# A change to a kernel

A Trainium2 kernel in Tile for eight cores. Each change is traced through the code before it is run; then its result is given, and at the end why.

## The inputs

From the reference program:

~~~python
kernel_name = 'mk_seq_preln_d1_jaxref_r8_7a6895'
_drawn_inputs = setup_float32
def setup_float32(seed: int=0):
    np.random.seed(seed)
    _w = jnp.asarray
    def _L0_attn_setup():
        import jax, jax.numpy as jnp
        import numpy as np
        HEAD_SIZE = 64
        key = jax.random.key(0)
        ks = jax.random.split(key, 5)
        B, N, D, H, E, O = (2, 256, 128, 16, HEAD_SIZE, 128)
        return {'query': jax.random.normal(ks[0], (B, N, D), dtype=jnp.float32), 'Wq': jax.random.normal(ks[1], (H, D, E), dtype=jnp.float32) / np.sqrt(D), 'Wk': jax.random.normal(ks[2], (H, D, E), dtype=jnp.float32) / np.sqrt(D), 'Wv': jax.random.normal(ks[3], (H, D, E), dtype=jnp.float32) / np.sqrt(D), 'Wp': jax.random.normal(ks[4], (H * E, O), dtype=jnp.float32) / np.sqrt(H * E), 'bp': jnp.zeros((O,), dtype=jnp.float32)}
    _L0_attn_in = _L0_attn_setup()
    def _L0_ffn_setup():
        import jax, jax.numpy as jnp
        import numpy as np
        EPS = 1e-06
        N_EXPERTS = 8
        def _rms_norm(x, scale, eps=EPS):
            mean_sq = jnp.mean(x.astype(jnp.float32) ** 2, axis=-1, keepdims=True)
            s = scale.astype(jnp.float32) * jax.lax.rsqrt(mean_sq + eps)
            return x * s.astype(x.dtype)
        def _dist2(x, y):
            nx = jnp.sum(x ** 2, axis=-1)[..., :, None]
            ny = jnp.sum(y ** 2, axis=-1)[..., None, :]
            return nx + ny - 2.0 * (x @ y.T)
        key = jax.random.key(0)
        ks = jax.random.split(key, 5)
        dim, hidden, E = (128, 256, N_EXPERTS)
        x = jax.random.normal(ks[0], (4, 256, dim), dtype=jnp.float32)
        scale = jnp.ones((dim,), dtype=jnp.float32)
        centroids = jax.random.normal(ks[1], (E, dim), dtype=jnp.float32)
        up_w = jax.random.normal(ks[2], (E, dim, hidden * 2), dtype=jnp.float32) * dim ** (-0.5)
        down_w = jax.random.normal(ks[3], (E, hidden, dim), dtype=jnp.float32) * hidden ** (-0.5)
        return {'x': x, 'scale': scale, 'centroids': centroids, 'up_w': up_w, 'down_w': down_w}
    _L0_ffn_in = _L0_ffn_setup()
    _d = {'L0_attn_query': _L0_attn_in['query'], 'L0_attn_Wq': _L0_attn_in['Wq'], 'L0_attn_Wk': _L0_attn_in['Wk'], 'L0_attn_Wv': _L0_attn_in['Wv'], 'L0_attn_Wp': _L0_attn_in['Wp'], 'L0_attn_bp': _L0_attn_in['bp'], 'L0_ffn_scale': _L0_ffn_in['scale'], 'L0_ffn_centroids': _L0_ffn_in['centroids'], 'L0_ffn_up_w': _L0_ffn_in['up_w'], 'L0_ffn_down_w': _L0_ffn_in['down_w']}
    _x0 = _d['L0_attn_query']
    _d['L0_attn_query'] = jax.random.normal(jax.random.fold_in(jax.random.key(0), 1), (8, 512, 128), dtype=_x0.dtype)
    del _x0
    return _d
def setup_float32(seed=0):
    import zlib
    import numpy as np
    out = dict(_drawn_inputs(seed))
    spreads = {'L0_attn_bp': (0.0, 0.1), 'L0_ffn_scale': (1.0, 0.2)}
    factors = {}
    for name, (base, spread) in spreads.items():
        noise = np.random.default_rng([zlib.crc32(name.encode()), seed]).standard_normal(out[name].shape)
        drawn = base * np.exp(spread * noise) if base else spread * noise
        out[name] = jnp.asarray(drawn.astype(out[name].dtype))
    for name, factor in factors.items():
        out[name] = (out[name] * factor).astype(out[name].dtype)
    return out
def setup_inputs():
    return {k: jnp.asarray(v).astype(jnp.bfloat16) for k, v in setup_float32(0).items()}
~~~

## The kernel

This version passes the check below.

~~~python
import concourse.bass as bass
import concourse.tile as tile
from concourse import mybir
from concourse.masks import make_identity
from concourse.kernels.custom_comms.mesh import tile_mesh_allgather_device
F32 = mybir.dt.float32
BF16 = mybir.dt.bfloat16
I32 = mybir.dt.int32
U32 = mybir.dt.uint32
ALU = mybir.AluOpType
ACT = mybir.ActivationFunctionType
AX = mybir.AxisListType
PSUM = bass.MemoryType.PSUM
N, D, H, E, NE, HID = 512, 128, 16, 64, 8, 256
NC = N // 128
GATHERS = ((0, 1), (2, 3))
ETYPE = mybir.EngineType
KRMS = (1.0 + 1e-6) ** -0.5
def input_shard_spec():
    return {"L0_attn_query": (("core_a", "core_b", "hbm"), None, None)}
def kernel(tc, ins, outs):
    nc = tc.nc
    out = outs[0]
    with (
        tc.tile_pool(name="const", bufs=1) as cp,
        tc.tile_pool(name="work", bufs=2) as wp,
        tc.tile_pool(name="ps_s", bufs=2, space=PSUM) as ps_s,
        tc.tile_pool(name="ps_m", bufs=4, space=PSUM) as ps_m,
    ):
        x_sb = cp.tile([128, NC, D], BF16, name="x_sb")
        wq = cp.tile([128, H, E], BF16, name="wq")
        wk = cp.tile([128, H, E], BF16, name="wk")
        wv = cp.tile([128, H, E], BF16, name="wv")
        wpj = cp.tile([128, 8, 128], BF16, name="wpj")
        bp = cp.tile([128, 128], BF16, name="bp")
        scl = cp.tile([128, 1], BF16, name="scl")
        cen = cp.tile([NE, 128], BF16, name="cen")
        upw = cp.tile([128, NE, 2 * HID], BF16, name="upw")
        dnw = cp.tile([128, 2, NE, 128], BF16, name="dnw")
        nc.sync.dma_start(out=x_sb[:], in_=ins["L0_attn_query"][0].rearrange("(p c) d -> p c d", c=NC))
        nc.scalar.dma_start(out=wq[:], in_=ins["L0_attn_Wq"].rearrange("h d e -> d h e"))
        nc.sync.dma_start(out=wk[:], in_=ins["L0_attn_Wk"].rearrange("h d e -> d h e"))
        nc.sync.dma_start(out=wv[:], in_=ins["L0_attn_Wv"].rearrange("h d e -> d h e"))
        nc.sync.dma_start(out=bp[:], in_=ins["L0_attn_bp"][:].unsqueeze(0).to_broadcast([128, 128]))
        nc.sync.dma_start(out=scl[:], in_=ins["L0_ffn_scale"][:].unsqueeze(1))
        nc.sync.dma_start(out=cen[:], in_=ins["L0_ffn_centroids"][:, :])
        wp_v = ins["L0_attn_Wp"].rearrange("(e c hl) o -> hl e c o", e=E, hl=2)
        for hl in range(2):
            nc.sync.dma_start(out=wpj[hl * 64:(hl + 1) * 64], in_=wp_v[hl])
        nc.sync.dma_start(out=upw[:], in_=ins["L0_ffn_up_w"].rearrange("e d h -> d e h"))
        for k in range(2):
            nc.sync.dma_start(out=dnw[:, k],
                              in_=ins["L0_ffn_down_w"][:, k * 128:(k + 1) * 128, :].rearrange("e p d -> p e d"))
        zer = cp.tile([128, 512], BF16, name="zer")
        nc.gpsimd.memset(zer[:], 0.0)
        ident = cp.tile([128, 128], BF16, name="ident")
        make_identity(nc, ident[:])
        eps5 = cp.tile([128, 1], F32, name="eps5")
        nc.gpsimd.memset(eps5[:], 1e-5)
        scr = cp.tile([128, 1], F32, name="scr")
        mhalf = cp.tile([128, 8], F32, name="mhalf")
        nc.gpsimd.memset(mhalf[:], -0.5)
        vv = cp.tile([128, NC, H, E + 1], BF16, name="vv")
        identf = cp.tile([128, 128], F32, name="identf")
        iota8 = cp.tile([128, 8], U32, name="iota8")
        ones_f = cp.tile([128, 128], F32, name="ones_f")
        xb = cp.tile([128, NC, D], F32, name="xb")
        def warm(n, pool=ps_m):
            pw = pool.tile([128, 512], F32, name="m" if pool is ps_m else "s")
            for _ in range(n):
                nc.tensor.matmul(pw[:], zer[:, 0:128], zer[:], start=True, stop=True)
        mv = cp.tile([128, NC, 2], F32, name="mv")
        rstd = cp.tile([128, NC], F32, name="rstd")
        ve = cp.tile([128, NC], F32, name="ve")
        xn = cp.tile([128, NC, D], BF16, name="xn")
        xnT = cp.tile([128, N], BF16, name="xnT")
        def ln1():
            warm(12)
            pt = ps_m.tile([128, N], BF16, name="m")
            nc.scalar.activation(scr[:], eps5[:], ACT.Sqrt)
            sts = [wp.tile([128, 6], F32, name=f"st{c}", bufs=1) for c in range(NC)]
            for c in range(NC):
                nc.vector.bn_stats(sts[c][:], x_sb[:, c, :])
                if c:
                    nc.vector.bn_aggr(mv[:, c - 1, :], sts[c - 1][:])
            nc.vector.bn_aggr(mv[:, 3, :], sts[3][:])
            nc.scalar.activation(ve[:], mv[:, :, 1], ACT.Sqrt, bias=eps5[:])
            nc.scalar.activation(scr[:], ve[:, 0:1], ACT.Exp, scale=0.0)
            nc.vector.reciprocal(rstd[:], ve[:])
            for c in range(NC):
                nc.vector.tensor_scalar(xn[:, c, :], x_sb[:, c, :], mv[:, c, 0:1], rstd[:, c:c + 1],
                                        ALU.subtract, ALU.mult)
                nc.tensor.transpose(pt[:, c * 128:(c + 1) * 128], xn[:, c, :], ident[:])
            nc.vector.tensor_copy(xnT[:], pt[:])
            warm(2)
        def pool_consts():
            nc.gpsimd.memset(vv[:, :, :, E:E + 1], 1.0)
            make_identity(nc, identf[:])
            nc.gpsimd.iota(iota8[:], pattern=[[1, 8]], base=0, channel_multiplier=0)
            nc.gpsimd.memset(ones_f[:], 1.0)
            for c in range(NC):
                nc.gpsimd.tensor_tensor(xb[:, c, :], x_sb[:, c, :], bp[:], ALU.add)
        qT = cp.tile([128, 8, N], BF16, name="qT")
        kT = cp.tile([128, 8, N], BF16, name="kT")
        def qproj(p):
            pq = ps_m.tile([128, 512], F32, name="m")
            nc.tensor.matmul(pq[:], wq[:, 2 * p:2 * p + 2, :].rearrange("p h e -> p (h e)"), xnT[:],
                             start=True, stop=True)
            nc.vector.tensor_copy(qT[:, p, :], pq[:])
        def kproj(p):
            pk = ps_m.tile([128, 512], F32, name="m")
            nc.tensor.matmul(pk[:], wk[:, 2 * p:2 * p + 2, :].rearrange("p h e -> p (h e)"), xnT[:],
                             start=True, stop=True)
            nc.scalar.copy(kT[:, p, :], pk[:])
        def vproj(g, c):
            wvf = wv[:].rearrange("p h e -> p (h e)")
            pv = ps_m.tile([128, 512], F32, name="m")
            nc.tensor.matmul(pv[:], xnT[:, c * 128:(c + 1) * 128], wvf[:, g * 512:(g + 1) * 512],
                             start=True, stop=True)
            nc.vector.tensor_copy(vv[:, c, g * 8:(g + 1) * 8, 0:E], pv[:].rearrange("p (h e) -> p h e", e=E))
        sclf = cp.tile([128, 1], F32, name="sclf")
        cT = cp.tile([128, NE], F32, name="cT")
        rows = cp.tile([128, 2, NE], F32, name="rows")
        def router_consts():
            cenf = cp.tile([NE, 128], F32, name="cenf")
            nc.vector.tensor_copy(cenf[:], cen[:])
            nc.vector.tensor_scalar(sclf[:], scl[:], KRMS, None, ALU.mult)
            pc = ps_m.tile([128, 512], F32, name="m")
            nc.tensor.transpose(pc[:, 0:NE], cenf[:], identf[0:NE, 0:NE])
            cc = cp.tile([128, 2, NE], F32, name="cc")
            nc.vector.tensor_scalar(cT[:], pc[:, 0:NE], sclf[:], -2.0, ALU.mult, ALU.mult)
            nc.vector.tensor_copy(cc[:, 0, :], cT[:])
            nc.vector.tensor_copy(cc[:, 1, :], pc[:, 0:NE])
            nc.vector.tensor_tensor(cc[:, 1, :], cc[:, 1, :], cc[:, 1, :], ALU.mult)
            yield
            pc2 = ps_m.tile([128, 512], F32, name="m")
            nc.tensor.matmul(pc2[:, 0:2 * NE], ones_f[:], cc[:].rearrange("p a e -> p (a e)"), start=True, stop=True)
            nc.vector.tensor_copy(rows[:].rearrange("p a e -> p (a e)"), pc2[:, 0:2 * NE])
        def scores(c, p):
            pp = wp.tile([128, 2, 4, 128], BF16, name="pp", bufs=4)
            s = ps_s.tile([128, 2, 4, 128], F32, name="s")
            for m in range(4):
                for hl in range(2):
                    r = slice(hl * 64, hl * 64 + 64)
                    nc.tensor.matmul(s[:, hl, m, :], kT[r, p, m * 128:(m + 1) * 128],
                                     qT[r, p, c * 128:(c + 1) * 128], start=True, stop=True)
            nc.scalar.activation(pp[:], s[:], ACT.Exp, scale=0.125)
            return pp
        def av(p, pp, o):
            for hl in range(2):
                for m in range(4):
                    nc.tensor.matmul(o[:, hl, :], pp[:, hl, m, :], vv[:, m, 2 * p + hl, :],
                                     start=(m == 0), stop=(m == 3))
        rcs = cp.tile([128, NC * H // 4, 4], F32, name="rcs")
        def ffn(ci, oT, mine, tail):
            px = ps_m.tile([128, 512], F32, name="m")
            for k in range(8):
                nc.tensor.matmul(px[:, 0:128], oT[:, k, :], wpj[:, k, :], start=(k == 0), stop=(k == 7))
            x1 = wp.tile([128, 128], F32, name="x1")
            x1T = wp.tile([128, 128], F32, name="x1T")
            st = wp.tile([128, 6], F32, name="st")
            mv2 = wp.tile([128, 2], F32, name="mv2")
            ve2 = wp.tile([128, 1], F32, name="ve2")
            ve3 = wp.tile([128, 1], F32, name="ve3")
            ra = wp.tile([128, 1], F32, name="ra")
            rb = wp.tile([128, 1], F32, name="rb")
            nc.vector.tensor_tensor(x1[:], px[:, 0:128], xb[:, ci, :], ALU.add)
            ph = ps_m.tile([128, 512], F32, name="m")
            nc.vector.bn_stats(st[:], x1[:])
            nc.vector.bn_aggr(mv2[:], st[:])
            nc.vector.tensor_scalar(ve2[:], mv2[:, 1:2], 1e-11 / (1.0 + 1e-6), None, ALU.add)
            nc.vector.tensor_scalar(ve3[:], mv2[:, 1:2], 1e-5, None, ALU.add)
            nc.gpsimd.tensor_tensor(ra[:], ve2[:], mhalf[:, 0:1], ALU.pow)
            nc.gpsimd.tensor_tensor(rb[:], ve3[:], mhalf[:, 0:1], ALU.pow)
            xs = wp.tile([128, 128], F32, name="xs")
            nc.gpsimd.tensor_scalar(xs[:], x1[:], mv2[:, 0:1], rb[:], ALU.subtract, ALU.mult)
            sk = wp.tile([128, 128], F32, name="sk")
            nc.gpsimd.tensor_tensor(sk[:], x1[:], xs[:], ALU.add)
            yield "A"
            nc.tensor.transpose(ph[:, 0:128], x1[:], identf[:])
            nc.scalar.copy(x1T[:], ph[:, 0:128])
            yield "B"
            pr = ps_m.tile([128, 512], F32, name="m")
            nc.tensor.matmul(pr[:, 0:NE], x1T[:], cT[:], start=True, stop=True)
            xhb = wp.tile([128, 128], BF16, name="xhb")
            nc.vector.tensor_scalar(xhb[:], x1[:], mv2[:, 0:1], ra[:], ALU.subtract, ALU.mult)
            su = wp.tile([128, 8], F32, name="su")
            nc.vector.scalar_tensor_tensor(su[:], rows[:, 0, :], mv2[:, 0:1], pr[:, 0:NE], ALU.mult, ALU.subtract)
            sc = wp.tile([128, 8], F32, name="sc")
            nc.vector.scalar_tensor_tensor(sc[:], su[:], ra[:], rows[:, 1, :], ALU.mult, ALU.subtract)
            mx = wp.tile([128, 8], F32, name="mx")
            nc.vector.max(mx[:], sc[:])
            ix = wp.tile([128, 8], U32, name="ix")
            nc.vector.max_index(ix[:], mx[:], sc[:])
            oh = wp.tile([128, 8], F32, name="oh")
            nc.vector.tensor_tensor(oh[:], iota8[:], ix[:, 0:1].to_broadcast([128, 8]), ALU.is_equal)
            xg = wp.tile([128, NE, 128], BF16, name="xg")
            if tail:
                for e in range(NE):
                    if e >= 5:
                        nc.scalar.activation(xg[:, e, :], xhb[:], ACT.Copy, scale=oh[:, e:e + 1])
                    else:
                        nc.vector.tensor_scalar(xg[:, e, :], xhb[:], oh[:, e:e + 1], None, ALU.mult)
            else:
                nc.gpsimd.tensor_tensor(xg[:], xhb[:].unsqueeze(1).to_broadcast([128, NE, 128]),
                                        oh[:].unsqueeze(2).to_broadcast([128, NE, 128]), ALU.mult)
            yield "C"
            yield "w"
            yield "w"
            xm = wp.tile([128, NE, 128], BF16, name="xm")
            if tail:
                pma = ps_s.tile([128, NE, 128], BF16, name="s")
                pmb = ps_s.tile([128, NE, 128], BF16, name="s")
                pm = [(pma if e < 5 else pmb)[:, e, :] for e in range(NE)]
            else:
                pma = ps_m.tile([128, NE, 128], BF16, name="m")
                pm = [pma[:, e, :] for e in range(NE)]
            for e in range(NE):
                nc.tensor.transpose(pm[e], xg[:, e, :], ident[:])
            if tail:
                nc.vector.tensor_scalar(xm[:, 0:5, :], pma[:, 0:5, :], sclf[:], None, ALU.mult)
                nc.scalar.activation(xm[:, 5:8, :], pmb[:, 5:8, :], ACT.Copy, scale=sclf[:])
            elif ci == 2:
                nc.scalar.activation(xm[:], pma[:], ACT.Copy, scale=sclf[:])
            else:
                nc.vector.tensor_scalar(xm[:], pma[:], sclf[:], None, ALU.mult)
            yield "D"
            hh = wp.tile([128, 2, 128], BF16, name="hh")
            pus = []
            def up(j):
                pu = ps_m.tile([128, 2, 128], F32, name="m")
                pus.append(pu)
                for ag in (1, 0):
                    for e in range(NE):
                        nc.tensor.matmul(pu[:, ag, :], upw[:, e, ag * 256 + j * 128:ag * 256 + j * 128 + 128],
                                         xm[:, e, :], start=(e == 0), stop=(e == NE - 1))
            def silu(j):
                pu = pus[j]
                tg = wp.tile([128, 128], BF16, name="tg")
                nc.scalar.activation(tg[:], pu[:, 1, :], ACT.Tanh, scale=0.5)
                hg = wp.tile([128, 128], BF16, name="hg")
                nc.vector.scalar_tensor_tensor(hg[:], tg[:], 1.0, pu[:, 1, :], ALU.add, ALU.mult)
                nc.vector.scalar_tensor_tensor(hh[:, j, :], hg[:], 0.5, pu[:, 0, :], ALU.mult, ALU.mult)
            for j in range(2):
                up(j)
                yield f"U{j}"
                silu(j)
                yield f"L{j}"
            z = wp.tile([128, NE, 128], BF16, name="z")
            nd = 5 if tail else 4
            if tail:
                pyd = ps_s.tile([128, NE, 128], F32, name="s")
                pya = ps_s.tile([128, NE, 128], F32, name="s")
            else:
                pyd = ps_m.tile([128, 4, 128], F32, name="m")
                pya = ps_m.tile([128, 4, 128], F32, name="m")
            def down(j):
                st, sp = j == 0, j == 1
                nc.tensor.matmul(pya[:, 0:8 - nd, :], hh[:, j, :], dnw[:, j, nd:8, :], start=st, stop=sp)
                nc.tensor.matmul(pyd[:, 0:4, :], hh[:, j, :], dnw[:, j, 0:4, :], start=st, stop=sp)
                if tail:
                    nc.tensor.matmul(pyd[:, 4:nd, :], hh[:, j, :], dnw[:, j, 4:nd, :], start=st, stop=sp)
            down(0)
            yield "W0"
            down(1)
            nc.vector.tensor_tensor(z[:, 0:nd, :], pyd[:, 0:nd, :],
                                    oh[:, 0:nd].unsqueeze(2).to_broadcast([128, nd, 128]), ALU.mult)
            for e in range(nd, 8):
                nc.scalar.activation(z[:, e, :], pya[:, e - nd, :], ACT.Copy, scale=oh[:, e:e + 1])
            yield "W"
            pz = ps_m.tile([128, 512], F32, name="m")
            for e in range(NE):
                nc.tensor.matmul(pz[:, 0:128], ident[:], z[:, e, :], start=(e == 0), stop=(e == NE - 1))
            nc.vector.tensor_tensor(mine, pz[:, 0:128], sk[:], ALU.add)
            yield "Z"
        out_v = out.rearrange("b (p c) d -> p b c d", c=NC)
        ons = [cp.tile([128, H, E], BF16, name=f"on{c}") for c in range(NC)]
        oTs = [cp.tile([128, 8, 128], BF16, name=f"oT{c}") for c in range(NC)]
        mines, everys = [], []
        for g, cs in enumerate(GATHERS):
            mines.append(cp.tile([128, len(cs), 128], BF16, name=f"mine{g}"))
            everys.append(cp.tile([128, 8, len(cs) * 128], BF16, name=f"every{g}"))
        def finish_chunk(c):
            gi = [c in cs for cs in GATHERS].index(True)
            cs = GATHERS[gi]
            yield from ffn(c, oTs[c], mines[gi][:, cs.index(c), :], c == NC - 1)
            if c == cs[-1]:
                tile_mesh_allgather_device(tc, everys[gi][:], mines[gi][:].rearrange("p c d -> p (c d)"),
                                           "R p f -> S p R f", replica_groups=[list(range(8))])
                nc.sync.dma_start(out=out_v[:, :, cs[0]:cs[-1] + 1, :],
                                  in_=everys[gi][:].rearrange("p r (c d) -> p r c d", d=128))
            yield "G"
        def transposes(c, half):
            po = ps_m.tile([128, 4, 128], BF16, name="m")
            for k in range(4):
                p = half * 4 + k
                nc.tensor.transpose(po[:, k, :], ons[c][:, 2 * p:2 * p + 2, :].rearrange("p h e -> p (h e)"), ident[:])
            nc.vector.tensor_copy(oTs[c][:, half * 4:half * 4 + 4, :], po[:])
        def normalise(c, g, o):
            rc = rcs[:, c * 4 + g, :]
            nc.vector.reciprocal(rc.unsqueeze(2), o[:, :, E:E + 1])
            nc.vector.tensor_tensor(ons[c][:, 4 * g:4 * g + 4, :], o[:, :, 0:E],
                                    rc.unsqueeze(2).to_broadcast([128, 4, E]), ALU.mult)
        order = [(0, 0), (1, 0), (0, 1), (0, 2), (1, 1), (0, 3), (1, 2), (1, 3)]
        order += [(c, g) for c in (2, 3) for g in range(4)]
        units = [(c, 2 * g + k) for c, g in order for k in range(2)]
        fill = [(lambda f=f, p=p: f(p)) for p in (2, 3, 4, 5) for f in (qproj, kproj)]
        fill += [(lambda c=c: vproj(1, c)) for c in range(NC)]
        fill += [(lambda f=f, p=p: f(p)) for p in (6, 7) for f in (qproj, kproj)]
        with tc.manual_schedule(engines={ETYPE.PE, ETYPE.Activation, ETYPE.DVE}):
            ln1()
            pool_consts()
            qproj(0)
            kproj(0)
            qproj(1)
            kproj(1)
            pps = {0: scores(0, 0)}
            for c in range(2):
                vproj(0, c)
            pps[1] = scores(0, 1)
            for c in range(2, 4):
                vproj(0, c)
            bg = []
            rcg = router_consts()
            pend = []
            def step():
                for c in list(bg):
                    label = next(tails[c], None)
                    if label in ("U0", "U1", "W0"):
                        next(tails[c])
                    if label == "G" or (c == 2 and label == "C"):
                        bg.remove(c)
            tails = {c: finish_chunk(c) for c in range(NC)}
            def to(c, label):
                while next(tails[c]) != label:
                    pass
            for i, (c, p) in enumerate(units):
                if i + 2 < len(units):
                    pps[i + 2] = scores(*units[i + 2])
                if fill:
                    fill.pop(0)()
                if i == len(units) - 1:
                    warm(2, ps_s)
                if i % 2 == 0:
                    o = ps_m.tile([128, 4, E + 1], F32, name="m")
                    step()
                elif i == 25:
                    step()
                av(p, pps.pop(i), o[:, (i % 2) * 2:(i % 2) * 2 + 2, :])
                if i % 2 == 0:
                    while pend:
                        pend.pop(0)()
                if i % 2 == 1:
                    normalise(c, p // 2, o)
                    step()
                if i == len(units) - 1:
                    to(2, "D")
                if fill:
                    fill.pop(0)()
                if i in (8, 9):
                    next(rcg, None)
                if p % 4 == 3:
                    pend.append(lambda c=c, p=p: transposes(c, p // 4))
                if p == 7:
                    pend.append(lambda c=c: bg.append(c))
            pend.pop(0)()
            to(3, "A")
            to(2, "L0")
            to(3, "C")
            to(2, "U1")
            to(3, "D")
            to(2, "W0")
            to(3, "L1")
            to(2, "W")
            to(3, "W")
            to(2, "G")
            to(3, "G")
~~~

## The check

Each version is built for the chip and then run in the instruction-level simulator with its race detector on. The run must end, and the outputs must be finite and agree with the reference within bounds. A version can fail by a data race, a semaphore race, a deadlock, NaN or inf, wrong values, a read of memory that it has not written, or a refusal by the build. The simulator fills memory that was never written with NaN and refuses most reads of bytes that still belong to an earlier tile. Tile gives a tile its slot at its first write; tiles of one tag take their slots in the order in which the code first writes them, while other ready work may be reordered; a deadlock over slots is found when the kernel is built.

## Change 1, to the kernel above

~~~diff
--- before.py
+++ after.py
@@ -160,18 +160,14 @@
             x1T = wp.tile([128, 128], F32, name="x1T")
             st = wp.tile([128, 6], F32, name="st")
             mv2 = wp.tile([128, 2], F32, name="mv2")
-            ve2 = wp.tile([128, 1], F32, name="ve2")
-            ve3 = wp.tile([128, 1], F32, name="ve3")
             ra = wp.tile([128, 1], F32, name="ra")
             rb = wp.tile([128, 1], F32, name="rb")
             nc.vector.tensor_tensor(x1[:], px[:, 0:128], xb[:, ci, :], ALU.add)
             ph = ps_m.tile([128, 512], F32, name="m")
             nc.vector.bn_stats(st[:], x1[:])
             nc.vector.bn_aggr(mv2[:], st[:])
-            nc.vector.tensor_scalar(ve2[:], mv2[:, 1:2], 1e-11 / (1.0 + 1e-6), None, ALU.add)
-            nc.vector.tensor_scalar(ve3[:], mv2[:, 1:2], 1e-5, None, ALU.add)
-            nc.gpsimd.tensor_tensor(ra[:], ve2[:], mhalf[:, 0:1], ALU.pow)
-            nc.gpsimd.tensor_tensor(rb[:], ve3[:], mhalf[:, 0:1], ALU.pow)
+            nc.gpsimd.tensor_scalar(ra[:], mv2[:, 1:2], 1e-11 / (1.0 + 1e-6), -0.5, ALU.add, ALU.pow)
+            nc.gpsimd.tensor_scalar(rb[:], mv2[:, 1:2], 1e-5, -0.5, ALU.add, ALU.pow)
             xs = wp.tile([128, 128], F32, name="xs")
             nc.gpsimd.tensor_scalar(xs[:], x1[:], mv2[:, 0:1], rb[:], ALU.subtract, ALU.mult)
             sk = wp.tile([128, 128], F32, name="sk")
@@ -197,7 +193,9 @@
             xg = wp.tile([128, NE, 128], BF16, name="xg")
             if tail:
                 for e in range(NE):
-                    if e >= 5:
+                    if e >= 6:
+                        nc.gpsimd.tensor_tensor(xg[:, e, :], xhb[:], oh[:, e:e + 1].to_broadcast([128, 128]), ALU.mult)
+                    elif e >= 4:
                         nc.scalar.activation(xg[:, e, :], xhb[:], ACT.Copy, scale=oh[:, e:e + 1])
                     else:
                         nc.vector.tensor_scalar(xg[:, e, :], xhb[:], oh[:, e:e + 1], None, ALU.mult)
@@ -226,26 +224,26 @@
                 nc.vector.tensor_scalar(xm[:], pma[:], sclf[:], None, ALU.mult)
             yield "D"
             hh = wp.tile([128, 2, 128], BF16, name="hh")
-            pus = []
-            def up(j):
-                pu = ps_m.tile([128, 2, 128], F32, name="m")
-                pus.append(pu)
-                for ag in (1, 0):
-                    for e in range(NE):
-                        nc.tensor.matmul(pu[:, ag, :], upw[:, e, ag * 256 + j * 128:ag * 256 + j * 128 + 128],
-                                         xm[:, e, :], start=(e == 0), stop=(e == NE - 1))
-            def silu(j):
-                pu = pus[j]
-                tg = wp.tile([128, 128], BF16, name="tg")
-                nc.scalar.activation(tg[:], pu[:, 1, :], ACT.Tanh, scale=0.5)
-                hg = wp.tile([128, 128], BF16, name="hg")
-                nc.vector.scalar_tensor_tensor(hg[:], tg[:], 1.0, pu[:, 1, :], ALU.add, ALU.mult)
-                nc.vector.scalar_tensor_tensor(hh[:, j, :], hg[:], 0.5, pu[:, 0, :], ALU.mult, ALU.mult)
+            pug = ps_m.tile([128, 2, 128], F32, name="m")
+            def up(dst, ag, j):
+                col = ag * 256 + j * 128
+                for e in range(NE):
+                    nc.tensor.matmul(dst, upw[:, e, col:col + 128], xm[:, e, :], start=(e == 0), stop=(e == NE - 1))
+            up(pug[:, 0, :], 1, 0)
+            up(pug[:, 1, :], 1, 1)
+            yield "U0"
+            tg = wp.tile([128, 2, 128], BF16, name="tg")
+            nc.scalar.activation(tg[:], pug[:], ACT.Tanh, scale=0.5)
+            hg = wp.tile([128, 2, 128], BF16, name="hg")
+            nc.vector.scalar_tensor_tensor(hg[:], tg[:], 1.0, pug[:], ALU.add, ALU.mult)
+            yield "L0"
+            pua = [ps_m.tile([128, 512], F32, name="m") for j in range(2)]
             for j in range(2):
-                up(j)
-                yield f"U{j}"
-                silu(j)
-                yield f"L{j}"
+                up(pua[j][:, 0:128], 0, j)
+            yield "U1"
+            for j in range(2):
+                nc.vector.scalar_tensor_tensor(hh[:, j, :], hg[:, j, :], 0.5, pua[j][:, 0:128], ALU.mult, ALU.mult)
+            yield "L1"
             z = wp.tile([128, NE, 128], BF16, name="z")
             nd = 5 if tail else 4
             if tail:
~~~

### Trace

1. Hunk by hunk.
 - Hunk 1 drops tags `ve2` and `ve3`. `ra` and `rb` are now written by one `nc.gpsimd.tensor_scalar` each, from `mv2[:, 1:2]` with immediates and ops add, pow. `mhalf` loses its readers.
 - Hunk 2 re-splits the tail's eight `xg` slices: DVE 0-3, ACT 4-5, Pool 6-7.
 - Hunk 3 replaces two per-j `pu` tiles by one gate tile `pug` [128,2,128] F32 and two `pua` tiles [128,512] F32, all tag "m" of `ps_m`. `tg` and `hg` grow to [128,2,128] BF16. The labels stay U0, L0, U1, L1.

2. Hunk 1, values. The old lines gave ra = (var + 1e-11/(1+1e-6))^-0.5 through `ve2` and `mhalf` = -0.5. The new op computes (var + same constant) pow -0.5, and `rb` does likewise with 1e-5. Operand order matters for pow: input is the base and the scalar the exponent, as with the earlier `ve2`, `mhalf` pair. The values agree.

3. Hunk 1, legality and writers. Is `mv2` written before the Pool read? `nc.vector.bn_aggr(mv2[:], st[:])` precedes it, and Tile tracks that read-after-write across engines. All operands are SBUF, so the Trainium skill's PSUM page, which bars GpSimd from PSUM, is not touched. The kernel already runs Pool `tensor_scalar` with two ops (`xs`) and Pool pow (`tensor_tensor`). The new op combines those two forms with immediates, which a small doubt remains about, since the skill does not list Pool's ALU ops per instruction. `rb` is then read by the Pool op for `xs`, a same-engine dependency, and every core stays on its own partitions there.

4. Hunk 2, coverage. e=0..3 go to DVE, e=4,5 to ACT, e=6,7 to Pool: eight slices, each written once. The transposes read `xg[:, e, :]` for all e. The split of `pma` (e<5) and `pmb` (e>=5) did not move, and `xm[:, 0:5, :]` with `xm[:, 5:8, :]` still read exactly the filled slices. The Pool operands are `xhb` and `oh[:, e:e + 1].to_broadcast([128, 128])`, both SBUF, starting at partition 0, both written on DVE above. The non-tail branch uses the same op with a wider broadcast. Closed.

5. Hunk 2, engine order. Pool is not in the manual set, so its instructions may be reordered. Could slices 6 and 7 fall behind something that needs them? The second all-gather needs `mines[1]`, which depends on those slices through z, so the scheduler cannot place it ahead as ready work. The first gather depends only on chunks 0 and 1. No cycle.

6. Hunk 3, arithmetic. `up(pug[:, 0, :], 1, 0)` uses col = 256, `up(pug[:, 1, :], 1, 1)` uses col 384: the gate half. `pua[j]` uses col 0 and 128: the linear half. `hh[:, j, :]` = (tanh(g/2)+1)·g·0.5·a, which is silu(g)·a as before. `hg[:, j, :]` pairs with `pua[j]`; indices match.

7. Hunk 3, accumulation bits. `pug` holds 256 fp32 = 1 KiB, one bank, with two groups. Does the second group's start spoil the first? The Trainium skill's PSUM page says a first matmul clears bits over the whole bank but not data, harming only a group still open. The first group runs e=0..7 to its stop before the second starts, and TensorE writes land in issue order. Data of `pug[:, 0, :]` survive. Each `pua[j]` has its own bank and one group.

8. Hunk 3, bank sharing. Tanh on ACT reads `pug`; `hg` on DVE reads `pug` and also `tg`, so it follows the tanh by data. PE no longer writes `pug` by then. `scalar_tensor_tensor` has one PSUM input in each new form. No collision.

9. Slots of "m" in the main loop: four, one bank each, beside `ps_s` with two tiles of 4 KiB: 4 + 4 = 8 banks, unchanged. `step()` advances past U0, U1 and W0 once more, so (U0,L0), (U1,L1), (W0,W) each finish in one call. At U1 two `pua` are live and are released by the DVE lines before L1. At an even i the step runs before `av` first writes `o`; at an odd i it runs after `normalise`. At i=25 the extra step runs with `o` live: 1 + 2 for chunk 1's next stage fits in 4. A chunk still takes 11 calls, so bg pacing and removals match. Chunk 2, appended at i=24, reaches "C" at i=26.

10. Slots in the ending, by trips. `to(2, "L0")`: `pug` of chunk 2 is written and read to its last use. `to(3, "C")`: `ph`, `pr` come and go. `to(2, "U1")`: both `pua` of chunk 2, 2 live. `to(3, "D")` uses `ps_s`. `to(2, "W0")`: L1 releases the `pua` pair; `pya` and `pyd` of chunk 2 are then written and stay held until W. `to(3, "L1")`: `pug` is slot 3, `pua[0]` slot 4, and `pua[1]` makes a fifth request while `pya` and `pyd` are still held. Is that a deadlock? The last readers of chunk 3's `pug` are the tanh and `hg`, issued before "L0", ahead of `pua` in the code. They need only chunk 3's gate matmuls, already earlier on PE. So `pug` frees a slot and `pua[1]` takes it. Slots come from a free pool, so the old, long-held `pya` need not be the one given up. Then `to(2, "W")` finishes `pya`, `pyd`.

11. Order on DVE and ACT in that stretch: chunk 2's L1 lines precede chunk 3's tanh and `hg`, and chunk 2's z lines come after chunk 3's L1. Nothing chunk 3 waits for stands behind the chunk 2 z lines. `pz` of either chunk finds slots free after W.

12. SBUF tags. `tg` and `hg` now take one slot per chunk with bufs=2. Chunk 0 leaves bg at i=23 before chunk 2 writes any of them, and chunks 2 and 3 overlap with exactly two. Growth is 256 bytes per slot each, partly offset by the dropped tags.

13. Weighing. No slice is left unwritten. The riskiest new access is chunk 3's `pua[1]` as the fifth "m" request; it closes by `nc.vector.scalar_tensor_tensor(hg[:], tg[:], 1.0, pug[:], ALU.add, ALU.mult)`, which ends `pug` earlier in program order. A smaller doubt is the Pool add-pow form. The forecast is a pass.

Verdict before the run: it passes the check (chance of passing: 85 in 100).

### Result

The version was refused by the build.

~~~text
AssertionError: tensor_scalar on nc.gpsimd: op0=add and op1=pow must each be one of bypass, add, subtract, mult, max, min, is_equal, is_gt, is_ge, is_le, is_lt, the Pool engine's TENSOR_SCALAR op set (neuron-cc: NCC_IXCG966 "Instruction engine check failed (Pool)"; a bit-vector op pair is a Vector-engine-only form there, NCC_IBIR766). not_equal and the bit-vector ops run on nc.vector.tensor_scalar; divide, pow, mod and abs_max on neither engine's tensor_scalar
~~~

## Trying a fix

The message names `op0=add and op1=pow` of a `tensor_scalar` on `nc.gpsimd`. Pool's list for that instruction has add but not pow, and the message denies pow to the Vector engine's form as well. Hunk 1 brings this about with the two lines that write `ra` and `rb` from `mv2[:, 1:2]`. The unchanged kernel took the power by `nc.gpsimd.tensor_tensor` with `mhalf`, a form the build accepted. A repair can supply that form again while the two adds stay off DVE, as hunk 1 set out to do. A Pool `tensor_scalar` with add alone can feed it. By the message, moving the pair to `nc.vector` would not help. The Pool lines of `xs` and of the new `xg` slices use only subtract and mult, so no other line has the slip.

~~~diff
--- before.py
+++ after.py
@@ -167,6 +167,10 @@
             nc.vector.bn_stats(st[:], x1[:])
             nc.vector.bn_aggr(mv2[:], st[:])
-            nc.gpsimd.tensor_scalar(ra[:], mv2[:, 1:2], 1e-11 / (1.0 + 1e-6), -0.5, ALU.add, ALU.pow)
-            nc.gpsimd.tensor_scalar(rb[:], mv2[:, 1:2], 1e-5, -0.5, ALU.add, ALU.pow)
+            ve2 = wp.tile([128, 1], F32, name="ve2")
+            ve3 = wp.tile([128, 1], F32, name="ve3")
+            nc.gpsimd.tensor_scalar(ve2[:], mv2[:, 1:2], 1e-11 / (1.0 + 1e-6), None, ALU.add)
+            nc.gpsimd.tensor_scalar(ve3[:], mv2[:, 1:2], 1e-5, None, ALU.add)
+            nc.gpsimd.tensor_tensor(ra[:], ve2[:], mhalf[:, 0:1], ALU.pow)
+            nc.gpsimd.tensor_tensor(rb[:], ve3[:], mhalf[:, 0:1], ALU.pow)
             xs = wp.tile([128, 128], F32, name="xs")
             nc.gpsimd.tensor_scalar(xs[:], x1[:], mv2[:, 0:1], rb[:], ALU.subtract, ALU.mult)
~~~

Add stands in the printed Pool list and the pow lines are those of the passing kernel, so the refusal should go and the values stay the same. The two small tiles return to SBUF with the old size. What remains is what the early refusal hid: chunk 3's second `pua` is a fifth request for four "m" slots while chunk 2's `pya` and `pyd` are held, and needs `pug` freed first. That release stands earlier in engine order, so a pass is likely. Chance of passing: 86 in 100.

The patched version passed the check.

The run confirms that Pool takes `tensor_scalar` with add alone and the two pow lines fed by it; it does not show the form on a chip, where the patched version was not run. The patch cures the fault for the check. It gives up the fusion into one instruction each and the dropped tiles, and keeps both adds off DVE. The fifth "m" request of the forecast brought no deadlock.

## Why change 1 failed

The deciding rule is the message's: each op of a Pool `tensor_scalar` must come from that instruction's own set, and the build asserts it. Which of the two lines raised it is not said; likely the `ra` line, the first traced. Before the change only adds stood in these `tensor_scalar` lines, on DVE, and pow went through `tensor_tensor`. The arithmetic never differed, only the instruction form.

On a chip. The build refuses this version, so no program exists and nothing reaches a chip.

The trace in hindsight. Step 3 went wrong. It noted that the new op "combines those two forms with immediates", kept "a small doubt", and let the line stand. It treated an op allowed in one instruction as allowed in another. Step 13 carried this on: it called the add-pow form the smaller doubt, below the slot request, and forecast a pass.

The printed code held a hint: the passing kernel spends two DVE adds, two extra tiles and a memset of `mhalf` to feed pow through `tensor_tensor`, and nowhere gives pow to a `tensor_scalar`. That is a hint only; the op set itself comes from the message.

Step 9 counts one tile short at i=25. The extra step does move chunk 1 through W0 to W, with `pyd` and `pya`, while `o`, first written in trip 24, is live. Chunk 2, appended in trip 24 after `av`, moves to "A" in the same step and writes `px`, so the count is at most 1 + 2 + 1, which still fits in 4. The patched version keeps the regrouped `pug` and `pua` tiles and builds, so step 10's answer on the slots, no deadlock, is borne out by that run.

To carry over. When a change writes a `tensor_scalar` or moves an op into one, check each of its ALU ops against the set that this instruction accepts on that engine; by the message, neither Pool nor the Vector engine takes pow there. An op that builds in `tensor_tensor`, as pow does here, is no evidence for `tensor_scalar`.
